# A change to a kernel

A Trainium2 kernel in raw Bass. Each change is traced through the code before it is run; then its result is given, and at the end why.

## The inputs

From the reference program:

~~~python
kernel_name = 'mk_decoder_preln_d2_seqx_r4_c01aa3'
~~~

The reference program's inputs, by name, type and shape:

~~~text
x: float32 [4, 1024, 256]
ctx_1024: float32 [4, 77, 256]
L0_attn_W_in: float32 [256, 1024]
L0_attn_conv_w: float32 [512, 4]
L0_attn_conv_b: float32 [512]
L0_attn_W_xproj: float32 [512, 48]
L0_attn_W_dt: float32 [16, 512]
L0_attn_b_dt: float32 [512]
L0_attn_A_log: float32 [512, 16]
L0_attn_D: float32 [512]
L0_attn_W_out: float32 [512, 256]
L0_ffn_router_w: float32 [256, 8]
L0_ffn_router_b: float32 [8]
L0_ffn_expert_w: float32 [8, 256, 256]
L0_ffn_expert_b: float32 [8, 256]
L1_attn_wq: float32 [256, 256]
L1_attn_wk: float32 [256, 256]
L1_attn_wv: float32 [256, 256]
L1_attn_wo: float32 [256, 256]
L1_xattn_Wq: float32 [256, 256]
L1_xattn_bq: float32 [256]
L1_xattn_Wk: float32 [256, 256]
L1_xattn_bk: float32 [256]
L1_xattn_Wv: float32 [256, 256]
L1_xattn_bv: float32 [256]
L1_xattn_Wo: float32 [256, 256]
L1_xattn_bo: float32 [256]
L1_ffn_wg: float32 [8, 256]
L1_ffn_bg: float32 [8]
L1_ffn_Wgate: float32 [8, 1024, 256]
L1_ffn_Wup: float32 [8, 1024, 256]
L1_ffn_Wdown: float32 [8, 256, 1024]
~~~

## The kernel

This version passes the check below. Parts that the changes do not touch are left out, as marked.

~~~python
from contextlib import ExitStack
import concourse.bass as bass
from concourse import mybir
import numpy as np
F32 = mybir.dt.float32
F32R = mybir.dt.float32r
BF16 = mybir.dt.bfloat16
I32 = mybir.dt.int32
U32 = mybir.dt.uint32
ALU = mybir.AluOpType
ACT = mybir.ActivationFunctionType
AX = mybir.AxisListType
P = 128
NB, SEQ, D = 4, 1024, 256
TOK = NB * SEQ
NT = TOK // P
KD = D // P
CH = 512
TC = CH // P
NCH = TOK // CH
# ... lines 21 to 32 left out
def after(eng, sem, i, per, k=None):
    eng.wait_ge(sem, i * per + (per if k is None else k))
def free(eng, sem, i, per, back=2):
    if not isinstance(i, int) or i >= back:
        eng.wait_ge(sem, (i - back + 1) * per)
def n_positive(n):
    return not isinstance(n, int) or n > 0
# ... lines 40 to 43 left out
        self.ident = self.sb(ctx, "ident", [P, P])
# ... lines 45 to 51 left out
    def sb(self, ctx, name, shape, dt=F32):
        return ctx.enter_context(self.nc.sbuf_tensor(name, shape, dt))
    def ps(self, ctx, name, shape, dt=F32):
        return ctx.enter_context(self.nc.psum_tensor(name, shape, dt))
    def sem(self, ctx, name):
        self.in_use.append(self.nc.alloc_semaphore(name=name))
        return self.in_use[-1]
# ... lines 59 to 63 left out
    def __init__(self, K, ctx, tag, heads_apart=False):
        nc = K.nc
        self.K, self.nc, self.heads_apart = K, nc, heads_apart
        sb = lambda n, s, d=F32: K.sb(ctx, f"{tag}_{n}", s, d)
# ... lines 68 to 74 left out
        sem = lambda n: K.sem(ctx, f"{tag}_{n}")
# ... lines 76 to 111 left out
    def scalar(self, eng, i, p, s_used=None, per_used=None):
# ... lines 113 to 119 left out
def load_and_constants(K):
    nc, io = K.nc, K.io
    with ExitStack() as c:
        s_x, s_c = K.sem(c, "ld_x"), K.sem(c, "ld_c")
# ... lines 124 to 136 left out
        def _(eng):
            eng.wait_ge(s_c, 1)
            nc.gpsimd.affine_select(out=K.ident[:, :], in_=K.ident[:, :], compare_op=ALU.not_equal, fill=1.0,
                                    base=0, pattern=[[-1, P]], channel_multiplier=1)
            nc.gpsimd.iota(K.iota8[:, :], pattern=[[1, 8]], base=0, channel_multiplier=0,
                           allow_small_or_imprecise_dtypes=True)
# ... lines 143 to 155 left out
def mamba(K):
    nc, io, R = K.nc, K.io, K.resid
    DI = io["mb_D"].shape[0]
    ME = DI // P
# ... lines 160 to 164 left out
    PAIRS = NST // 2
# ... lines 166 to 168 left out
    LAST = NCH - 1
    assert ME == TC == 4 and CPB == 2 and NCH > 2 and TAPS <= CH
    START = [("LN0", 0), ("LN1", 0), ("XC1", 0), ("XC2", 0), ("XC0", 0), ("XC3", 0), ("LN0", 1), ("LN1", 1),
# ... lines 172 to 183 left out
    with ExitStack() as c:
        sb = lambda n, s, d=F32: K.sb(c, f"mb_{n}", s, d)
        sem = lambda n: K.sem(c, f"mb_s_{n}")
# ... lines 187 to 215 left out
        s_w, s_in, s_x1, s_x2, s_a, s_set, s_diag, s_stats, s_mv, s_veps, s_rstd, s_xn = (
# ... lines 217 to 222 left out
        s_c = [sem(f"c{j}") for j in range(PAIRS)]
# ... lines 224 to 226 left out
        PLACE = {("LN0", 0): 6, ("LN1", 0): 0, ("XC1", 0): 1, ("XC2", 0): 2, ("XC0", 0): 3, ("XC3", 0): 4, ("LN0", 1): 5,
# ... lines 228 to 233 left out
        def bank_free(eng, name, ch):
            if (name, ch) not in START:
                eng.wait_ge(s_read, use(name, ch) - 1)
            else:
                before = [n for n in START[:START.index((name, ch))] if PLACE[n] == PLACE[name, ch]]
# ... lines 239 to 282 left out
        def step_sizes(eng, unit, ch, m):
            nth = ch * ME + m
# ... lines 285 to 295 left out
        def _(eng):
# ... lines 297 to 303 left out
            def moments(ch):
# ... lines 305 to 320 left out
            def scans(G):
# ... lines 322 to 324 left out
                if ch % 2 == 0:
                    eng.wait_ge(s_dec, 2 * G + 2)
                    both = lambda T: T[r][:, :, :].rearrange("p k t -> p (k t)")
# ... lines 328 to 424 left out
        def _(eng):
# ... lines 426 to 493 left out
            def rounded(ch, m):
                nth = ch * ME + m
# ... lines 496 to 501 left out
            def logarithm(ch, m):
                nth = ch * ME + m
# ... lines 504 to 617 left out
            def transpose(ch, k):
                if k == 0:
                    eng.wait_ge(s_xn, (ch + 1) * TC)
                bank_free(eng, f"LN{k}", ch)
                for t in range(TC):
                    last = nc.tensor.transpose(psum(f"LN{k}", ch)[:, t * P:(t + 1) * P], xn[:, t, k * P:(k + 1) * P], K.ident[:, :])
                last.then_inc(s_A, 1)
# ... lines 625 to 747 left out
        self.eng, self.sem, self.i, self.size, self.n = eng, sem, i, size, 0
# ... lines 749 to 759 left out
def _context_and_route(K, table):
    nc, io, R = K.nc, K.io, K.resid
    NE = io["t1_w"].shape[0]
    RB = 4
# ... lines 764 to 772 left out
    with ExitStack() as c:
        sb = lambda n, s, d=F32: K.sb(c, f"cr_{n}", s, d)
        sem = lambda n: K.sem(c, f"cr_{n}")
# ... lines 776 to 778 left out
        ones, before = sb("ones", [P, P]), sb("before", [P, P])
# ... lines 780 to 800 left out
        s_in, s_set, s_A, s_read, s_h, s_gelu, s_g, s_o, s_res, s_shift = (
# ... lines 802 to 807 left out
        s_out = [sem(f"out{q}") for q in range(RB)]
# ... lines 809 to 948 left out
        def _(eng):
# ... lines 950 to 964 left out
            def scatter(ch):
# ... lines 966 to 968 left out
                for t in range(TC):
                    nc.gpsimd.indirect_dma_start(K.h1_sorted, bass.IndirectOffsetOnAxis(ap=slot[q][:, t:t + 1], axis=0),
                                                 rows_[q][:, t, :], None).then_inc(s_out[q], 16)
# ... lines 972 to 978 left out
            nc.gpsimd.affine_select(out=before[:, :], in_=before[:, :], compare_op=ALU.is_ge, fill=0.0, base=-1,
                                    pattern=[[1, P]], channel_multiplier=-1).then_inc(s_set, 1)
# ... lines 981 to 988 left out
            for q in range(RB):
                eng.wait_ge(s_out[q], NCH // RB * 16 * TC)
        @block.scalar
        def _(eng):
# ... lines 993 to 997 left out
            def normalise(ch):
                q = ch % RB
                eng.wait_ge(s_shift, ch + 1)
                if ch >= RB:
                    eng.wait_ge(s_out[q], ch // RB * 16 * TC)
# ... lines 1003 to 1039 left out
        def _(eng):
# ... lines 1041 to 1086 left out
            eng.wait_ge(s_in, ALL_IN)
# ... lines 1088 to 1105 left out
def _expert_units(K, table):
    nc, io = K.nc, K.io
    NE = io["t1_w"].shape[0]
    BUFS = 4
    with ExitStack() as c:
        sb = lambda n, s, d=F32: K.sb(c, f"eu_{n}", s, d)
        sem = lambda n: K.sem(c, f"eu_{n}")
# ... lines 1113 to 1118 left out
        to = [sb(f"to{q}", [P, 2], U32) for q in range(BUFS)]
# ... lines 1120 to 1123 left out
        s_w, s_h, s_out = ([sem(f"{n}{q}") for q in range(BUFS)] for n in ("ws", "hs", "out"))
        s_in, s_set, s_mine, s_tp, s_hT, s_o, s_y, s_blank, s_meta = (
# ... lines 1126 to 1130 left out
        def _(eng):
            for i, n in enumerate(SLOTS1):
# ... lines 1133 to 1137 left out
                eng.dma_start(h[q][:, 0:n, :], K.h1_sorted[bass.ds(r, n * P), :].rearrange("(a p) d -> p a d", p=P)).then_inc(s_h[q], 16)
        @block.gpsimd
        def _(eng):
            nc.gpsimd.iota(number[:, :], pattern=[[0, 1]], base=0, channel_multiplier=1,
                           allow_small_or_imprecise_dtypes=True).then_inc(s_set, 1)
            nc.gpsimd.iota(aside[:, :, :], pattern=[[P, 2 * BUFS]], base=0, channel_multiplier=1,
                           allow_small_or_imprecise_dtypes=True).then_inc(s_set, 1)
            for i, n in enumerate(SLOTS1):
                q = i % BUFS
                eng.wait_ge(s_meta, i + 1)
                for a in range(n):
                    eng.wait_ge(s_y, upto[i] + a + 1)
                    nc.gpsimd.indirect_dma_start(K.y1_tokens, bass.IndirectOffsetOnAxis(ap=to[q][:, a:a + 1], axis=0),
                                                 y[q][:, a, :], None).then_inc(s_out[q], 16)
            for i in range(len(SLOTS1) - BUFS, len(SLOTS1)):
                eng.wait_ge(s_out[i % BUFS], written[i])
        @block.scalar
        def _(eng):
            eng.wait_ge(s_set, 3)
            eng.dma_start(b[0:NE, :], io["t1_b"]).then_inc(s_in, 16)
            for i in range(len(SLOTS1)):
# ... lines 1159 to 1162 left out
                eng.dma_start(w[q][:, :, :], io["t1_w"][bass.ds(x, 1), :, :].rearrange("a (k p) n -> p (a k) n", p=P)).then_inc(s_w[q], 16)
        @block.vector
        def _(eng):
# ... lines 1166 to 1168 left out
            def addresses(i):
                q, n = i % BUFS, SLOTS1[i]
                eng.wait_ge(s_h[q], 16 * (i // BUFS + 1))
                if i >= BUFS:
                    eng.wait_ge(s_out[q], written[i - BUFS])
# ... lines 1174 to 1192 left out
        def _(eng):
# ... lines 1194 to 1217 left out
            eng.wait_ge(s_in, 16)
# ... lines 1219 to 1223 left out
class SlotTable:
    def __init__(self, K, ctx, tag, twos, ones, ne, served=0):
        self.nc, self.twos, self.ones, self.ne, self.upto = K.nc, twos, ones, ne, twos + (ones + 1) // 2
        self.served = served
        sb = lambda n, shape: K.sb(ctx, f"{tag}_{n}", shape)
        self.region = sb("region", [P, ne])
        self.number, self.unit, self.base, self.count = sb("number", [P, 64]), sb("unit", [P, ne]), sb("base", [P, ne]), sb("count", [P, ne])
# ... lines 1231 to 1238 left out
    def numbers(self, eng):
        self.nc.gpsimd.iota(self.number[:, :], pattern=[[1, 64]], base=0, channel_multiplier=0,
                            allow_small_or_imprecise_dtypes=True).then_inc(self.s_number, 1)
# ... lines 1242 to 1300 left out
def self_attention(K):
    with ExitStack() as c:
        q_rows, k_rows = (K.sb(c, f"sa_{n}_rows", [P, NT // 2, 2, D]) for n in ("q", "k"))
        v_dram = K.nc.dram_tensor("sa_v_dram", [TOK, D], F32).ap()
        _project_qkv(K, q_rows, k_rows, v_dram)
        _attend(K, q_rows, k_rows, v_dram)
def _project_qkv(K, q_rows, k_rows, v_dram):
    nc, io = K.nc, K.io
    with ExitStack() as c:
        ln = LayerNormFront(K, c, "qk", heads_apart=True)
        sb = lambda n, s, d=F32: K.sb(c, f"qk_{n}", s, d)
        sem = lambda n: K.sem(c, f"qk_{n}")
        w = sb("w", [P, KD, 3, D])
        v_rows = [sb(f"v_rows{p}", [P, TC, D]) for p in range(2)]
# ... lines 1315 to 1317 left out
        s_in, s_mm, s_q, s_v = (sem(n) for n in ("in", "mm", "q", "v"))
        s_out = [sem(f"out{p}") for p in range(2)]
# ... lines 1320 to 1323 left out
        def _(eng):
            def gathered(i):
                src = K.y1_tokens[0:TOK, :].rearrange("(p t) d -> p t d", p=P)[:, i * TC:(i + 1) * TC, :]
                eng.dma_start(y[i][:, :, :], src).then_inc(s_y[i], 16)
            gathered(0)
            for n, name in enumerate(("sa_wqT", "sa_wkT", "sa_wvT")):
                eng.dma_start(w[:, :, n, :], io[name].rearrange("(k p) n -> p k n", p=P)).then_inc(s_in, 16)
# ... lines 1331 to 1344 stand in the diff
                row = K.resid[:, i * TC + t, :]
                nc.vector.scalar_tensor_tensor(row, y[i][:, t, :], K.gate[:, i * TC + t:i * TC + t + 1], row, ALU.mult, ALU.add).then_inc(s_add, 1)
            eng.wait_ge(s_add, TC * (i + 1))
        def front(i, p):
            return ([("vector", lambda eng: gather(eng, i, p)), ("vector", lambda eng: ln.statistics(eng, i, p)), ("gpsimd", lambda eng: ln.gpsimd(eng, i, p))],
                    [("vector", lambda eng: ln.normalise(eng, i, p))],
                    [("tensor", lambda eng: ln.tensor(eng, i, p)), ("scalar", lambda eng: ln.scalar(eng, i, p, s_mm, TC))])
        def project(i, p, t):
            n = i * TC + t
            def rows_of(rows_):
                return rows_[:, bass.ds(i * (TC // 2) + t // 2, 1), t % 2, :].rearrange("p a d -> p (a d)")
            def pe(eng):
                if t == 0:
                    after(eng, ln.s_xnT, i, KD)
                if t >= 2 or n_positive(i):
# ... lines 1360 to 1366 left out
                                            start=(k == 0), stop=(k == KD - 1))
                last.then_inc(s_mm, 1)
            def dve(eng):
                after(eng, s_mm, i, TC, t + 1)
                nc.vector.tensor_scalar(rows_of(q_rows), pQK[t % 2][:, 0, :], 0.25, None, ALU.mult).then_inc(s_q, 1)
# ... lines 1372 to 1378 stand in the diff
        def step(i, p, more=True):
            ahead = front(i + 1, 1 - p) if more else ([], [], [])
            tile = [project(i, p, t) for t in range(TC)]
            return [ahead[0], tile[0], ahead[1], tile[1], tile[2], ahead[2], tile[3]]
        def emit(name, eng):
# ... lines 1384 to 1396 left out
        def _(eng):
            eng.wait_ge(s_in, 48)
            emit("tensor", eng)
def _attend(K, q_rows, k_rows, v_dram):
    nc, io, R = K.nc, K.io, K.resid
    HD = 16
    C16 = D // HD
    ROWS = P // 2
    NPOS = ROWS * C16
    QB = NPOS // P
    RB = ROWS // QB
    NEG = -3e38
    HALF = NPOS // 2
    R32 = ROWS // 2
    TURN = 4
    NE = 5
    with ExitStack() as c:
        sb = lambda n, s, d=F32: K.sb(c, f"at_{n}", s, d)
# ... lines 1415 to 1426 stand in the diff
        qT = [sb(f"qT{p}", [P, 2, NPOS], F32R) for p in range(2)]
        kT = [sb(f"kT{p}", [P, 2, NPOS], F32R) for p in range(2)]
        nmrow = [sb(f"nmrow{p}", [P, NPOS], F32R) for p in range(2)]
        nmT = [sb(f"nmT{p}", [4 * QB, P], F32R) for p in range(2)]
        v = [sb(f"v{p}", [P, 2, QB, 32]) for p in range(TURN)]
        nm_of = sb("nm_of", [P, 2, 2, QB])
# ... lines 1433 to 1438 stand in the diff
        wei = sb("wei", [P, 2, C16 // 2, HD])
        weiT = sb("weiT", [P, 2, 2, ROWS])
        pF = [K.ps(c, f"at_pF{q}", [P, 512]) for q in range(2)]
        pS = [K.ps(c, f"at_pS{a}", [P, 512]) for a in range(2)]
        pE = [K.ps(c, f"at_pE{a}", [P, 512]) for a in range(2)]
        pO = [K.ps(c, f"at_pO{q}", [P, 512]) for q in range(2)]
        (s_in, s_c, s_m, s_ord, s_oT, s_half, s_hl, s_t, s_tA, s_tD, s_sc, s_max, s_nm, s_nmT, s_nmc, s_st, s_ex, s_fix, s_pv,
         s_ob, s_bk, s_tot, s_inv, s_wei, s_wT, s_wTc, s_f, s_res) = (sem(n) for n in (
# ... lines 1447 to 1453 stand in the diff
        row_of = lambda T, i: flat(T[:, bass.ds(i, 1), :])
        side = lambda a: slice(a * ROWS, (a + 1) * ROWS)
        S_PARTS = [(qb, w0, min((qb + 1) * P, w0 + 512)) for qb in range(QB) for w0 in range(0, (qb + 1) * P, 512)]
        NSP = len(S_PARTS)
        S_SIZES = [3, 3, 2, 3, 3, 3, 3, 2, 2]
        S_ORDER, extra, count = [], 1, [0, 0]
        for size in S_SIZES:
            for a in [1, 0] + [extra] * (size - 2):
                S_ORDER.append((count[a], a))
                count[a] += 1
            extra = 1 - extra if size % 2 else extra
        NS = len(S_ORDER)
        assert NS == 2 * NSP and count == [NSP, NSP]
        S_AT = [sum(S_SIZES[:n]) for n in range(len(S_SIZES) + 1)]
# ... lines 1468 to 1475 left out
        LAST = {(hf, acc_of(hf, kb)): (hf, kb) for s in SLOTS for hf, kb in s}
        FIRST = {}
        for s in SLOTS:
            for hf, kb in s:
                FIRST.setdefault((hf, acc_of(hf, kb)), (hf, kb))
        BY_ACT, BY_DVE = [0, 1, 2, 4, 5, 6], [3, 7]
        def turned(eng, pair, g):
            if g in BY_ACT:
# ... lines 1484 to 1493 stand in the diff
                eng.wait_ge(s_nmc, 2 * pair - 1)
            elif g == 1 and (not isinstance(pair, int) or pair >= 2):
                eng.wait_ge(s_res, 2 * pair - 3)
            elif g == 1 and pair == 1:
                turned(eng, 0, 7)
            for cc in range(4):
                part = qk_hl[:, lo + cc, w, :, :, :, :].rearrange("p a x y d -> p (a x y d)").bitcast(F32)
                last = nc.tensor.transpose(bank[:, cc * P:(cc + 1) * P], part, K.ident[:, :])
            last.then_inc(s_t, 1)
        def turn(eng, copy, pair, b, g, signal):
            w, lo, bank = g // 4, 4 * (g % 4), pF[g % 2]
            if g in (0, 3) and (not isinstance(pair, int) or pair >= 2):
                eng.wait_ge(s_st, 2 * NG * (2 * pair - 2))
            eng.wait_ge(s_t, 8 * pair + g + 1)
            if w == 0:
                copy(qT[b][:, :, :].rearrange("x h (b c r) -> x c (h b) r", c=C16, r=RB)[:, lo:lo + 4, :, :],
                     bank[:, :].rearrange("x (c k r) -> x c k r", c=4, r=RB)).then_inc(signal, 1)
# ... lines 1511 to 1516 stand in the diff
            diag = w1 == (qb + 1) * P
            b, h = x // 2 % 2, x % 2
            if k == 0 and h == 0:
# ... lines 1520 to 1541 stand in the diff
            if n_positive(t):
                eng.wait_ge(s_nmT, t)
            nc.vector.tensor_tensor(nm[:, :, :], nm_of[:, 0, :, :], nm_of[:, 1, :, :], ALU.min).then_inc(s_nm, 1)
            eng.wait_ge(s_nm, 3 * t + 1)
            nc.vector.tensor_copy(nm_hl[:, :, 0, :], nm[:, :, :]).then_inc(s_nm, 1)
            eng.wait_ge(s_nm, 3 * t + 2)
            nc.vector.tensor_tensor(nm_hl[:, :, 1, :], nm[:, :, :], nm_hl[:, :, 0, :].bitcast(F32), ALU.subtract).then_inc(s_nm, 1)
        def pe_max(eng, t):
# ... lines 1550 to 1554 left out
            nc.tensor.transpose(pF[0][0:4 * QB, 0:P], nm_hl[:, :, :, :].rearrange("p a x b -> p (a x b)").bitcast(F32),
                                K.ident[:, :]).then_inc(s_nmT, 1)
        def act_max(eng, t, x):
            eng.wait_ge(s_nmT, t + 1)
            nc.scalar.copy(nmT[x % 2][:, :], pF[0][0:4 * QB, 0:P]).then_inc(s_nmc, 1)
        def sp_max(eng, t, x):
# ... lines 1561 to 1563 left out
            for a in range(2):
                eng.dma_start(nmrow[x % 2][a * ROWS:a * ROWS + 2, :].bitcast(F32).rearrange("x (b q) -> x b q", q=P),
                              nmT[x % 2][a * 2 * QB:(a + 1) * 2 * QB, :].bitcast(F32)).then_inc(s_row[x % 2], 16)
        def sp_v(eng, t, x):
            if not isinstance(t, int) or t >= TURN:
                eng.wait_ge(s_pv, NG * (t - TURN + 1))
            for a in range(2):
                src = v_dram[bass.ds(t * P + a * ROWS, ROWS), :].rearrange("(kb r) (c d) -> (r c) kb d", r=RB, d=HD)
                eng.dma_start(v[x % TURN][:, a, :, 0:HD], src).then_inc(s_v[x % TURN], 16)
        def pe_exponent(eng, t, x, g, a):
# ... lines 1574 to 1576 left out
            if g or n_positive(t):
# ... lines 1578 to 1583 left out
            for n, (at, w, kb, q0) in enumerate(parts):
                nc.tensor.matmul(pE[a][:, at:at + w], kT[b][side(a), h, kb * P:(kb + 1) * P], qT[b][side(a), h, q0:q0 + w],
                                 start=(n == 0), stop=False, skip_group_check=True)
            for n, (at, w, kb, q0) in enumerate(parts):
                last = nc.tensor.matmul(pE[a][:, at:at + w], two_ones[side(a), :], nmrow[h][side(a), q0:q0 + w],
                                        start=False, stop=n == len(parts) - 1, skip_group_check=True)
            last.then_inc(s_st, 1)
        def act_exponent(eng, t, g, a):
            eng.wait_ge(s_st, t * 2 * NG + 2 * g + a + 1)
            if a == 0 and (g >= NE or n_positive(t)):
                back = g - NE if g >= NE else max(x for x in range(NG) if x % NE == g) - NG
                eng.wait_ge(s_pv, t * NG + back + 1)
            nc.scalar.activation(e[g % NE][:, a, :], pE[a][:, :], ACT.Exp).then_inc(s_ex, 1)
        def pool_keep(eng, t, g):
            eng.wait_ge(s_ex, t * 2 * NG + 2 * g + 2)
            at = 0
            for hf, kb in SLOTS[g]:
                block = e[g % NE][:, :, at:at + P].rearrange("k a (c r) -> k a c r", r=RB)
# ... lines 1602 to 1616 stand in the diff
        def pe_product(eng, t, x, use, g):
            if g == 0:
                eng.wait_ge(s_v[x % TURN], 32 * use + 32)
                if n_positive(t):
                    eng.wait_ge(s_ob, 2 * t)
# ... lines 1622 to 1625 left out
            for hf, kb in SLOTS[g]:
                w = width(hf, kb)
                for a in range(2):
                    acc = acc_of(hf, kb)
                    j = 2 * a + acc
                    first, final = FIRST[hf, acc] == (hf, kb), LAST[hf, acc] == (hf, kb)
                    last = nc.tensor.matmul(pO[hf][32 * j:32 * j + 32, HALF - w:HALF], v[x % TURN][:, a, kb, :],
                                            e[g % NE][:, a, at:at + w], start=first, stop=final, skip_group_check=True)
                    if first and w < HALF:
                        last = nc.tensor.matmul(pO[hf][32 * j:32 * j + 32, 0:HALF - w], zero_bf[:, :],
                                                ident_bf[:, 0:HALF - w], start=False, stop=True, skip_group_check=True)
                at += w
            last.then_inc(s_pv, 1)
        def left(f):
            return (o_sb[:, :, f, :].rearrange("x c (b r) -> x c b r", r=RB),
                    pO[f][:, :].rearrange("x (b c r) -> x c b r", c=C16, r=RB))
        def act_left(eng, t):
            eng.wait_ge(s_pv, NG * t + NG)
            if n_positive(t):
# ... lines 1645 to 1652 left out
        def dve_total(eng, t, half):
            back = pF[half][:, :].rearrange("p (k n d) -> p k d n", n=2, d=32)[:, :, 0:HD + 1, :]
            eng.wait_ge(s_bk, 2 * t + half + 1)
            nc.vector.tensor_reduce(total[:, 4 * half:4 * half + 4, :, :].rearrange("p c a d -> p (c a) d"), back,
                                    axis=AX.X, op=ALU.add).then_inc(s_tot, 1)
        def dve_divide(eng, t):
# ... lines 1659 to 1661 left out
            nc.vector.reciprocal(inv[:, :, :], total[:, :, :, HD]).then_inc(s_inv, 1)
# ... lines 1663 to 1665 left out
            nc.vector.tensor_tensor(wei[:, :, :, :].rearrange("p a c d -> p c a d"), total[:, :, :, 0:HD],
                                    inv[:, :, :].unsqueeze(3).to_broadcast([P, C16 // 2, 2, HD]), ALU.mult).then_inc(s_wei, 1)
# ... lines 1668 to 1672 left out
        def act_wei(eng, t):
# ... lines 1674 to 1676 left out
            nc.scalar.copy(weiT[:, :, :, :].rearrange("p c a r -> p a c r"),
                           pF[1][:, 0:D].rearrange("p (a c r) -> p a c r", a=2, c=2)).then_inc(s_wTc, 1)
# ... lines 1679 to 1684 left out
        def dve_add(eng, t):
            eng.wait_ge(s_f, t + 1)
            row = row_of(R, t)
            nc.vector.tensor_tensor(row, row, pF[1][:, D:2 * D], ALU.add).then_inc(s_res, 1)
        def dve_stats(eng, t):
            eng.wait_ge(s_res, t + 1)
            if t >= 2:
                eng.wait_ge(s_moments, t - 1)
            nc.vector.bn_stats(stats[:, t % 2, :], row_of(R, t)).then_inc(s_bn, 1)
        def dve_moments(eng, t):
            eng.wait_ge(s_bn, t + 1)
            nc.vector.bn_aggr(K.cross.moments[:, t, :], stats[:, t % 2, :]).then_inc(s_moments, 1)
        def tensor(eng, i, x, use, pair, before=True, nxt=True, far=True):
            turns = far and x % 2 == 0
            def group(g):
                ahead = 1 if g < 6 else 2
                on = nxt if g < 6 else far
                base = S_AT[g + 3] if g < 6 else S_AT[g - 6]
# ... lines 1703 to 1763 left out
        def scalar(eng, i, x, pair, before=True, nxt=True, far=True):
# ... lines 1765 to 1777 left out
        def vector(eng, i, x, pair, before=True, nxt=True, far=True):
            turns = far and x % 2 == 0
            def scores(g, lo, hi):
                ahead = 1 if g < 6 else 2
                if nxt if g < 6 else far:
                    base = S_AT[g + 3] if g < 6 else S_AT[g - 6]
# ... lines 1784 to 1805 left out
            if before:
# ... lines 1807 to 1809 left out
            if before:
                dve_stats(eng, i - 1)
        def gpsimd(eng, i, x, pair, splits=True):
            split = lambda lo, hi: [pool_split(eng, pair, n) for n in range(lo, hi) if splits]
# ... lines 1814 to 1829 left out
        def sync(eng, i, x, nxt=True, far=True):
            if far:
                sp_v(eng, i + 2, x + 2)
            if nxt:
                sp_max(eng, i + 1, x + 1)
        FULL = 2
        flags = lambda i: dict(nxt=i + 1 < NT, far=i + 2 < NT)
# ... lines 1837 to 1852 stand in the diff
            for i in range(FULL, NT):
                fill_rows(K, eng, K.h_sorted, i - FULL, NT - FULL, s_blanks)
                sync(eng, i, i, **flags(i))
                if 8 <= i < 8 + 3 * CrossConstants.PARTS and i % 3 == 2:
                    K.cross.load(eng, (i - 8) // 3, s_cross)
            eng.wait_ge(s_blanks, 16 * (NT - FULL))
# ... lines 1859 to 1895 stand in the diff
                dve_score(eng, 0, k)
            dve_max_parts(eng, 0)
            for k in range(HEAD):
                dve_score(eng, 1, k)
            for i in range(NT):
                vector(eng, i, i, i // 2 + 1, before=i > 0, **flags(i))
# ... lines 1902 to 1907 left out
        def _(eng):
            for g in BY_ACT:
                turn(eng, nc.scalar.copy, 0, 0, g, s_tA)
            act_max(eng, 0, 0)
            for i in range(NT):
                scalar(eng, i, i, i // 2 + 1, before=i > 0, **flags(i))
            act_left(eng, NT - 1)
# ... lines 1915 to 1931 stand in the diff
                tensor(eng, i, i, i // TURN, i // 2 + 1, before=i > 0, **flags(i))
            pe_product(eng, NT - 1, NT - 1, (NT - 1) // TURN, NG - 1)
            eng.wait_ge(s_ob, 2 * NT)
            eng.wait_ge(s_tot, 2 * NT - 2)
# ... lines 1936 to 1940 left out
class CrossConstants:
    PARTS = 5
    def __init__(self, K, ctx):
        sb = lambda n, shape: K.sb(ctx, f"xc_{n}", shape)
        NE = K.io["t2_router"].shape[1]
        self.moments = sb("moments", [P, NT, 2])
# ... lines 1947 to 1951 left out
    def load(self, eng, part, s_cross):
        io = self.io
        def start(dst, src):
            self.loads += 1
            eng.dma_start(dst, src).then_inc(s_cross, 16)
        def matrix(dst, name):
            start(dst[:, :, :], io[name].rearrange("(k p) n -> p k n", p=P))
        if part == 0:
            for k in range(KD):
                start(self.ctxT[:, k, :, :], io["ctxT"][:, k * P:(k + 1) * P, :].rearrange("b p s -> p b s"))
        elif part == 1:
# ... lines 1963 to 1974 left out
def fill_rows(K, eng, sorted_, part, parts, s_fill):
    rows = sorted_.shape[0] // P
    lo, hi = part * rows // parts, (part + 1) * rows // parts
    dst = sorted_.rearrange("(p a) d -> p a d", p=P)[:, lo:hi, :]
    eng.dma_start(dst, K.blank[:, :].unsqueeze(1).to_broadcast([P, hi - lo, ROW])).then_inc(s_fill, 16)
# ... lines 1980 to 1992 left out
def _cross_attention(K, table, load_weights):
    nc, io, R = K.nc, K.io, K.resid
    HD = 16
    NH = D // HD
    HM = P // HD
    NE = io["t2_router"].shape[1]
    SCALE = float(HD) ** -0.5
    RB = 4
    DRAIN = 42
    CLOSER = 2
    def chunk_at(n, lag, first=0):
        last = NCH - 1
# ... lines 2005 to 2020 left out
    with ExitStack() as c:
        sb = lambda n, s, d=F32: K.sb(c, f"xa_{n}", s, d)
        sem = lambda n: K.sem(c, f"xa_{n}")
# ... lines 2024 to 2028 left out
        ones, before = sb("ones", [P, P]), sb("before", [P, P])
        ktwo = sb("ktwo", [P, KD, NB, 2, CTX])
        v = sb("v", [CTX, NB, HM, 2, 2 * HD])
        qT = [sb(f"qT{q}", [P, KD, CH]) for q in range(2)]
        top = sb("top", [P, NH])
        e = [sb(f"e{q}", [P, NH, CTX]) for q in range(3)]
        kT = e[2][:, 0:KD * NB, :].rearrange("p (k b) s -> p k b s", b=NB)
# ... lines 2036 to 2054 left out
        pS = K.ps(c, "xa_pS", [P, 4, 512])
        pT = [K.ps(c, f"xa_pT{q}", [P, CH]) for q in range(2)]
        pM, pO = K.ps(c, "xa_pM", [P, 512]), K.ps(c, "xa_pO", [P, 512])
        s_in, s_set, s_kT, s_kTc, s_kp, s_vp, s_vc = (sem(n) for n in ("in", "set", "kTp", "kTc", "kp", "vp", "vc"))
# ... lines 2059 to 2061 left out
        s_best, s_index, s_f, s_behind, s_e2, s_whole, s_w0, s_row, s_chosen, s_pairs, s_sofar = (
            sem(n) for n in ("best", "index", "f", "behind", "e2", "whole", "w0", "row", "chosen", "pairs", "sofar"))
        s_picked, s_slotf, s_slot, s_meta, s_table = (sem(n) for n in ("picked", "slotf", "slot", "meta", "table"))
        s_zero, s_bo, s_logit, s_home = sem("zero"), sem("bos"), sem("logits"), sem("home")
        s_out = [sem(f"out{q}") for q in range(RB)]
# ... lines 2067 to 2070 left out
        def _(eng):
            eng.dma_start(bv[:, :], io["xa_bv"].partition_broadcast(P)).then_inc(s_in, 16)
            eng.dma_start(bo[:, :], io["xa_bo"].partition_broadcast(P)).then_inc(s_in, 16)
# ... lines 2074 to 2080 left out
        def _(eng):
# ... lines 2082 to 2086 left out
            def moments(ch):
# ... lines 2088 to 2099 left out
            def largest(n):
# ... lines 2101 to 2103 left out
                nc.vector.tensor_reduce(of_group(top), scores, axis=AX.X, op=ALU.max).then_inc(s_top, 1)
            def subtract(n):
# ... lines 2106 to 2108 left out
                nc.vector.tensor_tensor(e[n % 3][:, :, :].rearrange("p (r x) s -> p r x s", r=4), scores,
                                        of_group(top).unsqueeze(3).to_broadcast([P, 4, 4, CTX]), ALU.subtract).then_inc(s_sub, 1)
            def sums(n):
# ... lines 2112 to 2114 left out
                nc.vector.tensor_reduce(total[:, :], e[n % 3][:, :, :], axis=AX.X, op=ALU.add).then_inc(s_tot, 1)
# ... lines 2116 to 2125 left out
            def normalise(ch):
                q = ch % RB
                eng.wait_ge(s_rs, ch + 1)
                if ch >= RB:
                    eng.wait_ge(s_out[q], ch // RB * 16 * TC * TOP)
                for t in range(TC):
                    nc.vector.tensor_scalar(rows_[q][:, t, 0:D], R[:, ch * TC + t, :], mv[:, t, 0:1], rstd[:, t:t + 1],
                                            ALU.subtract, ALU.mult).then_inc(s_rows, 1)
# ... lines 2134 to 2144 left out
            def numbers(ch):
                eng.wait_ge(s_index, (ch + 1) * TC)
                nc.vector.tensor_copy(index_f[:, :, :], index[:, :, 0:TOP]).then_inc(s_f, 1)
                nc.vector.tensor_tensor(behind[:, :], best[:, :, 1], best[:, :, 0], ALU.subtract).then_inc(s_behind, 1)
# ... lines 2149 to 2168 left out
            def shares(ch):
# ... lines 2170 to 2179 left out
                nc.vector.scalar_tensor_tensor(rows_[q][:, :, D + 1], e2[:, :], 1.0, rows_[q][:, :, D], ALU.subtract, ALU.mult).then_inc(s_row, 1)
# ... lines 2181 to 2185 left out
            def slots_of(ch):
                eng.wait_ge(s_picked, ch + 1)
                nc.vector.tensor_reduce(slot_f[:, :, :], picked[:, :, :, :], axis=AX.X, op=ALU.add).then_inc(s_slotf, 1)
            def whole_slots(ch):
                eng.wait_ge(s_slotf, ch + 1)
                if ch >= RB:
                    eng.wait_ge(s_out[ch % RB], ch // RB * 16 * TC * TOP)
                nc.vector.tensor_copy(slot[ch % RB][:, :, :], slot_f[:, :, :]).then_inc(s_slot, 1)
# ... lines 2194 to 2201 left out
            nc.vector.memset(before[:, :], 1.0).then_inc(s_set, 1)
            nc.vector.memset(sofar[0][:, 0, :], 0.0).then_inc(s_zero, 1)
            eng.wait_ge(s_rs0, 1)
            for t in range(TC):
                nc.vector.tensor_scalar(xn[:, t, :], R[:, t, :], moments0[:, t, 0:1], rstd0[:, t:t + 1], ALU.subtract, ALU.mult).then_inc(s_xn, 1)
            nc.vector.memset(v[:, :, :, :, :], 0.0)
            eng.wait_ge(s_set, 5)
            nc.vector.tensor_reduce(own2[:, :], own[:, :].rearrange("p (r a) -> p a r", a=2), axis=AX.X, op=ALU.add).then_inc(s_set, 1)
            eng.wait_ge(s_set, 6)
            for m in range(KD):
                eng.wait_ge(s_kTc, m + 1)
                for a in range(2):
                    nc.vector.tensor_scalar(ktwo[:, m, :, a, :], kT[:, m, :, :], own2[:, a:a + 1], None, ALU.mult).then_inc(s_kp, 1)
# ... lines 2215 to 2220 left out
            for n in range(DRAIN):
# ... lines 2222 to 2224 left out
                if n == 0:
                    eng.wait_ge(s_in, 32)
# ... lines 2227 to 2270 left out
        def _(eng):
# ... lines 2272 to 2281 left out
            def normalise(ch):
                eng.wait_ge(s_rs0, 2)
                eng.wait_ge(s_A, NTH["LN1", ch - 1] + 1)
                for t in range(TC):
                    tile = ch * TC + t
                    nc.gpsimd.tensor_scalar(xn[:, t, :], R[:, tile, :], moments0[:, tile, 0:1], rstd0[:, tile:tile + 1],
                                            ALU.subtract, ALU.mult).then_inc(s_xn, 1)
# ... lines 2289 to 2302 left out
            nc.gpsimd.affine_select(out=before[:, :], in_=before[:, :], compare_op=ALU.is_ge, fill=0.0, base=-1,
                                    pattern=[[1, P]], channel_multiplier=-1).then_inc(s_set, 1)
# ... lines 2305 to 2308 left out
            nc.gpsimd.affine_select(out=own[:, :], in_=own[:, :], compare_op=ALU.is_ge, fill=0.0, base=0,
                                    pattern=[[-HD, HM]], channel_multiplier=1).then_inc(s_set, 1)
            eng.wait_ge(s_set, 4)
            nc.gpsimd.affine_select(out=own[:, :], in_=own[:, :], compare_op=ALU.is_ge, fill=0.0, base=HD - 1,
                                    pattern=[[HD, HM]], channel_multiplier=-1).then_inc(s_set, 1)
# ... lines 2314 to 2419 left out
        def _(eng):
# ... lines 2421 to 2424 left out
            def scores(n):
# ... lines 2426 to 2430 left out
                for m in range(KD):
                    for r in range(4):
                        part = slice(32 * r, 32 * r + 32)
# ... lines 2434 to 2541 left out
def _expert_slots(K, table, weights, s_w, load_weights):
# ... lines 2543 to 2547 left out
    LAST = len(SLOTS) - 1
    with ExitStack() as c:
        sb = lambda n, s, d=F32: K.sb(c, f"et_{n}", s, d)
        sem = lambda n: K.sem(c, f"et_{n}")
# ... lines 2552 to 2559 left out
        other, to = [sb(f"other{q}", [P, 2]) for q in range(2)], [sb(f"to{q}", [P, 2], U32) for q in range(2)]
# ... lines 2561 to 2568 left out
        s_out = [sem(f"out{q}") for q in range(2)]
        pC = K.ps(c, "et_pC", [P, 512])
        s_tp, s_hT, s_gu, s_silu, s_m, s_o, s_y, s_second, s_share, s_missed, s_below, s_count, s_other, s_blank, s_set, s_meta = (
# ... lines 2572 to 2594 left out
        def _(eng):
            nc.gpsimd.iota(row[:, :], pattern=[[0, 2]], base=0, channel_multiplier=1, allow_small_or_imprecise_dtypes=True)
            nc.gpsimd.iota(unpaid[:, :], pattern=[[0, 1]], base=P - 1 - TOK, channel_multiplier=-1, allow_small_or_imprecise_dtypes=True)
            nc.gpsimd.iota(down_from[:, :], pattern=[[-1, P]], base=P - 1, channel_multiplier=0,
                           allow_small_or_imprecise_dtypes=True).then_inc(s_set, 1)
# ... lines 2600 to 2663 left out
            def transpose(i):
                q, w = i % 2, SLOTS[i]
                eng.wait_ge(s_h[q], (i // 2) * 16 + 16)
                if i > 0:
                    eng.wait_ge(s_hT, i)
                for k in range(KD):
                    for a in range(w):
                        last = nc.tensor.transpose(pT[:, k, a * P:(a + 1) * P], h[q][:, a, k * P:(k + 1) * P], K.ident[:, :])
                last.then_inc(s_tp, 1)
# ... lines 2673 to 2719 left out
        K = Kernel(nc, ctx, io)
# ... lines 2721 to 2724 left out
        K.cross = CrossConstants(K, ctx)
# ... lines 2726 to 2760 left out
~~~

## The check

Each version is built for the chip and then run in the instruction-level simulator with its race detector on. The run must end, and the outputs must be finite and agree with the reference within bounds. A version can fail by a data race, a semaphore race, a deadlock, NaN or inf, wrong values, a read of memory that it has not written, or a refusal by the build. The simulator fills memory that was never written with NaN and refuses most reads of bytes that still belong to an earlier tile.

## Change 1, to the kernel above

~~~diff
--- before.py
+++ after.py
@@ -1331,14 +1331,15 @@
             def tail(i, p):
                 after(eng, s_v, i, TC)
                 for t in range(TC):
-                    of_pair = v_dram[bass.ds(i * CH + (t // 2) * 2 * P, 2 * P), :].rearrange("(h a r) d -> a h r d", h=2, a=2)
-                    eng.dma_start(of_pair[t % 2], v_rows[p][:, t, :]).then_inc(s_out[p], 16)
+                    for h in range(2):
+                        first = i * CH + (t // 2) * 2 * P + h * P + t % 2 * (P // 2)
+                        eng.dma_start(v_dram[first:first + P // 2, :], v_rows[p][h * (P // 2):(h + 1) * (P // 2), t, :]).then_inc(s_out[p], 16)
             for i in range(1, NCH):
                 gathered(i)
             for i in range(NCH):
                 tail(i, i % 2)
             for p in range(2):
-                eng.wait_ge(s_out[p], 16 * TC * (NCH // 2))
+                eng.wait_ge(s_out[p], 32 * TC * (NCH // 2))
         def gather(eng, i, p):
             eng.wait_ge(s_y[i], 16)
             for t in range(TC):
@@ -1372,7 +1373,7 @@
                 nc.vector.tensor_copy(rows_of(k_rows), pQK[t % 2][:, 1, :]).then_inc(s_q, 1)
             def act(eng):
                 if t == 0 and i >= 2:
-                    eng.wait_ge(s_out[p], (i // 2) * (16 * TC))
+                    eng.wait_ge(s_out[p], (i // 2) * (32 * TC))
                 after(eng, s_mm, i, TC, t + 1)
                 nc.scalar.copy(v_rows[p][:, t, :], pV[t % 2][:, :]).then_inc(s_v, 1)
             return [("tensor", pe), ("vector", dve), ("scalar", act)]
@@ -1415,12 +1416,10 @@
         sem = lambda n: K.sem(c, f"at_{n}")
         wo = sb("wo", [P, KD, D])
         ident_bf = sb("ident_bf", [P, P], BF16)
-        after_bf = sb("after_bf", [P, P], BF16)
         ident_half = sb("ident_half", [P, 2, P], BF16)
         after_half = sb("after_half", [P, 2, P], BF16)
         zero_bf = sb("zero_bf", [P, 32], BF16)
-        order_row = sb("order_row", [P, P])
-        order_col = sb("order_col", [P, 1])
+        order_col = sb("order_col", [P, 2])
         number_row = sb("number_row", [P, P])
         two_ones = sb("two_ones", [P, P], F32R)
         qk_hl = sb("qk_hl", [P, C16, 2, 2, 2, 2, HD], F32R)
@@ -1433,6 +1432,7 @@
         nm = sb("nm", [P, 2, QB])
         nm_hl = sb("nm_hl", [P, 2, 2, QB], F32R)
         e = [sb(f"e{g}", [P, 2, 512]) for g in range(NE)]
+        order_row = [e[0][:, 0, h * P:(h + 1) * P] for h in range(2)]
         o_sb = sb("o_sb", [P, C16, 2, R32])
         total = sb("total", [P, C16 // 2, 2, HD + 1])
         inv = sb("inv", [P, C16 // 2, 2])
@@ -1447,7 +1447,7 @@
              "in", "c", "m", "ord", "ordT", "half", "hl", "t", "tA", "tD", "sc", "max", "nms", "nmTs", "nmc", "st", "ex", "fix", "pv",
              "ob", "bk", "tot", "invs", "weis", "wT", "wTc", "f", "res"))
         s_row, s_blanks = [sem(f"row{p}") for p in range(2)], sem("blanks")
-        s_cross, s_bn, s_moments = sem("cross"), sem("bn"), sem("moments")
+        s_cross, s_bn, s_moments, s_const, s_hlk = sem("cross"), sem("bn"), sem("moments"), sem("const"), sem("hlk")
         stats = sb("stats", [P, 2, 6])
         s_v = [sem(f"v{p}s") for p in range(TURN)]
         flat = lambda a: a.rearrange("p a d -> p (a d)")
@@ -1484,10 +1484,14 @@
                 eng.wait_ge(s_tA, pair * len(BY_ACT) + BY_ACT.index(g) + 1)
             else:
                 eng.wait_ge(s_tD, pair * len(BY_DVE) + BY_DVE.index(g) + 1)
+        def splits_to(pair, n):
+            return n + 1 + (8 * pair - 4 if pair else 0)
         def pe_turn(eng, pair, g):
             w, lo, bank = g // 4, 4 * (g % 4), pF[g % 2]
-            if g % 4 == 0:
-                eng.wait_ge(s_hl, 8 * pair + 4 + g)
+            if g == 4 and pair == 0:
+                eng.wait_ge(s_hlk, 4)
+            elif g % 4 == 0:
+                eng.wait_ge(s_hl, splits_to(pair, 3 + g))
             if g >= 2:
                 turned(eng, pair, g - 2)
             elif g == 0 and n_positive(pair):
@@ -1511,6 +1515,10 @@
             else:
                 copy(kT[b][:, :, :].rearrange("x h (r c) -> x (h r) c", c=C16)[:, :, lo:lo + 4],
                      bank[:, :].rearrange("x (c k) -> x k c", c=4)).then_inc(signal, 1)
+        def score_bank(t, k):
+            a = S_ORDER[k][1]
+            nth = len([x for x in range(k) if S_ORDER[x][1] == a])
+            return (pE if t == 0 and nth % 2 else pS)[a]
         def pe_score(eng, t, x, pair, k):
             n, a = S_ORDER[k]
             qb, w0, w1 = S_PARTS[n]
@@ -1520,22 +1528,25 @@
                 turned(eng, pair, 6)
                 turned(eng, pair, 7)
             before = [x for x in range(k) if S_ORDER[x][1] == a]
-            if before:
+            if t == 0 and len(before) >= 2:
+                eng.wait_ge(s_max, before[-2] + 1)
+            elif t > 0 and before:
                 eng.wait_ge(s_max, t * NS + before[-1] + 1)
             elif n_positive(t):
                 eng.wait_ge(s_max, (t - 1) * NS + max(x for x in range(NS) if S_ORDER[x][1] == a) + 1)
-            last = nc.tensor.matmul(pS[a][:, 0:w1 - w0], qT[b][side(a), h, qb * P:(qb + 1) * P], kT[b][side(a), h, w0:w1],
+            out = score_bank(t, k)
+            last = nc.tensor.matmul(out[:, 0:w1 - w0], qT[b][side(a), h, qb * P:(qb + 1) * P], kT[b][side(a), h, w0:w1],
                                     start=True, stop=not diag)
             if diag:
                 for h in range(2):
-                    last = nc.tensor.matmul(pS[a][:, w1 - w0 - P:w1 - w0], ident_half[side(a), h, :], after_half[side(a), h, :],
+                    last = nc.tensor.matmul(out[:, w1 - w0 - P:w1 - w0], ident_half[side(a), h, :], after_half[side(a), h, :],
                                             start=False, stop=h == 1)
             last.then_inc(s_sc, 1)
         def dve_score(eng, t, k):
             n, a = S_ORDER[k]
             qb, w0, w1 = S_PARTS[n]
             eng.wait_ge(s_sc, t * NS + k + 1)
-            nc.vector.tensor_reduce(nm_of[:, w0 // 512, a, qb:qb + 1], pS[a][:, 0:w1 - w0], axis=AX.X,
+            nc.vector.tensor_reduce(nm_of[:, w0 // 512, a, qb:qb + 1], score_bank(t, k)[:, 0:w1 - w0], axis=AX.X,
                                     op=ALU.max, negate=True).then_inc(s_max, 1)
         def dve_max_parts(eng, t):
             eng.wait_ge(s_max, t * NS + NS)
@@ -1602,15 +1613,25 @@
                 nc.gpsimd.affine_select(out=block, in_=block, compare_op=ALU.is_ge, fill=0.0, base=0,
                                         pattern=[[0, 2], [1, C16], [C16, RB]], channel_multiplier=-1).then_inc(s_fix, 1)
                 at += width(hf, kb)
-        def pool_split(eng, pair, n):
+        def split_parts(pair, n):
             w, lo, a = n // 4, n // 2 % 2, n % 2
             both = (q_rows, k_rows)[w][:, bass.ds(pair, 1), a, :].rearrange("p o (c d) -> p (o c) d", d=HD
                                                                            ).unsqueeze(2).to_broadcast([P, C16, 2, HD])
             part = lambda x: (qk_hl[:, :, 0, a, :, x, :], qk_hl[:, :, 1, a, x, :, :])[w]
-            if n == 0 and n_positive(pair):
+            return both, part, lo
+        def dve_split(eng, n):
+            both, part, lo = split_parts(0, n)
+            if lo:
+                eng.wait_ge(s_hlk, n - 5)
+                nc.vector.tensor_tensor(part(1), both, part(0).bitcast(F32), ALU.subtract).then_inc(s_hlk, 1)
+            else:
+                nc.vector.tensor_copy(part(0), both).then_inc(s_hlk, 1)
+        def pool_split(eng, pair, n):
+            both, part, lo = split_parts(pair, n)
+            if n == 0 and pair > 0:
                 eng.wait_ge(s_t, 8 * pair)
             if lo:
-                eng.wait_ge(s_hl, 8 * pair + n - 1)
+                eng.wait_ge(s_hl, splits_to(pair, n - 2))
                 nc.gpsimd.tensor_tensor(part(1), both, part(0).bitcast(F32), ALU.subtract).then_inc(s_hl, 1)
             else:
                 nc.gpsimd.tensor_copy(part(0), both).then_inc(s_hl, 1)
@@ -1837,16 +1858,12 @@
         block = c.enter_context(nc.Block())
         @block.sync
         def _(eng):
+            for t in range(2):
+                sp_v(eng, t, t)
             for k, rows_ in enumerate(io["sa_woT"].rearrange("(cp k d) n -> k cp d n", k=2, d=HD)[k] for k in range(2)):
                 for cp in range(C16 // 2):
                     eng.dma_start(wo[cp * HD:(cp + 1) * HD, k, :], rows_[cp]).then_inc(s_in, 16)
-            eng.wait_ge(s_m, 3)
-            for h in range(2):
-                for a in range(2):
-                    eng.dma_start(ident_half[side(a), h, :], ident_bf[side(h), :]).then_inc(s_half, 16)
-                    eng.dma_start(after_half[side(a), h, :], after_bf[side(h), :]).then_inc(s_half, 16)
-            for t in range(2):
-                sp_v(eng, t, t)
+            eng.wait_ge(s_c, 2)
             sp_max(eng, 0, 0)
             for i in range(FULL):
                 sync(eng, i, i)
@@ -1859,37 +1876,42 @@
             eng.wait_ge(s_cross, 16 * K.cross.loads)
         @block.gpsimd
         def _(eng):
-            nc.gpsimd.iota(order_row[:, :].rearrange("p (c r) -> p c r", r=RB), pattern=[[1, C16], [C16, RB]], base=0,
-                           channel_multiplier=0, allow_small_or_imprecise_dtypes=True).then_inc(s_ord, 1)
+            for h in range(2):
+                nc.gpsimd.iota(order_row[h].rearrange("p (a c r) -> p a c r", a=2, r=RB), pattern=[[0, 2], [1, ROWS // RB], [C16, RB]],
+                               base=h * (ROWS // RB), channel_multiplier=0, allow_small_or_imprecise_dtypes=True).then_inc(s_ord, 1)
             nc.gpsimd.iota(number_row[:, :], pattern=[[1, P]], base=0, channel_multiplier=0,
                            allow_small_or_imprecise_dtypes=True).then_inc(s_ord, 1)
-            eng.wait_ge(s_c, 1)
+            for n in range(4):
+                pool_split(eng, 0, n)
             nc.gpsimd.tensor_copy(ident_bf[:, :], K.ident[:, :]).then_inc(s_m, 1)
-            for pair in range(2):
-                for n in range(8):
-                    pool_split(eng, pair, n)
+            for p in range(TURN):
+                nc.gpsimd.memset(v[p][:, :, :, HD:HD + 1], 1.0)
+                nc.gpsimd.memset(v[p][:, :, :, HD + 1:32], 0.0)
+            for p in range(2):
+                nc.gpsimd.memset(nmrow[p][:, :].bitcast(F32), 0.0).then_inc(s_c, 1)
+            for n in range(8):
+                pool_split(eng, 1, n)
             for i in range(NT):
                 gpsimd(eng, i, i, i // 2 + 2, splits=i // 2 + 2 < NT // 2)
         @block.vector
         def _(eng):
+            for n in range(4, 8):
+                dve_split(eng, n)
+            nc.vector.memset(ident_half[:, :, :], 0.0).then_inc(s_const, 1)
+            eng.wait_ge(s_oT, 2)
+            nc.vector.tensor_copy(order_col[:, :], pF[0][:, 0:2 * P].rearrange("p (h x) -> p h x", h=2)[:, :, 0]).then_inc(s_const, 1)
+            eng.wait_ge(s_const, 2)
+            eng.wait_ge(s_ord, 3)
+            for h in range(2):
+                nc.vector.tensor_scalar(after_half[:, h, :], number_row[:, :], order_col[:, h:h + 1], NEG, ALU.is_gt, ALU.mult).then_inc(s_half, 1)
+                for a in range(2):
+                    nc.vector.tensor_copy(ident_half[side(a), h, side(h)], K.ident[side(a), side(a)]).then_inc(s_half, 1)
             nc.vector.memset(zero_bf[:, :], 0.0)
             nc.vector.memset(nm_of[:, :, :, :], -NEG)
-            nc.vector.memset(two_ones[:, :].bitcast(F32), 0.0)
-            eng.drain().then_inc(s_c, 1)
-            eng.wait_ge(s_c, 1)
+            nc.vector.memset(two_ones[:, :].bitcast(F32), 0.0).then_inc(s_const, 1)
+            eng.wait_ge(s_const, 3)
             for a in range(2):
-                nc.vector.memset(two_ones[a * ROWS:a * ROWS + 2, :].bitcast(F32), 1.0)
-            for p in range(2):
-                nc.vector.memset(nmrow[p][:, :].bitcast(F32), 0.0)
-            for p in range(TURN):
-                nc.vector.memset(v[p][:, :, :, HD:HD + 1], 1.0)
-                nc.vector.memset(v[p][:, :, :, HD + 1:32], 0.0)
-            eng.drain().then_inc(s_c, 1)
-            eng.wait_ge(s_oT, 1)
-            eng.wait_ge(s_ord, 2)
-            nc.vector.tensor_copy(order_col[:, :], pF[0][:, 0:1]).then_inc(s_m, 1)
-            eng.wait_ge(s_m, 2)
-            nc.vector.tensor_scalar(after_bf[:, :], number_row[:, :], order_col[:, 0:1], NEG, ALU.is_gt, ALU.mult).then_inc(s_m, 1)
+                nc.vector.memset(two_ones[a * ROWS:a * ROWS + 2, :].bitcast(F32), 1.0).then_inc(s_const, 1)
             turn(eng, nc.vector.tensor_copy, 0, 0, 3, s_tD)
             turn(eng, nc.vector.tensor_copy, 0, 0, 7, s_tD)
             for k in range(NS):
@@ -1915,17 +1937,20 @@
             act_wei(eng, NT - 1)
         @block.tensor
         def _(eng):
-            eng.wait_ge(s_ord, 1)
-            nc.tensor.transpose(pF[0][:, 0:P], order_row[:, :], K.ident[:, :]).then_inc(s_oT, 1)
-            eng.wait_ge(s_in, 16 * C16)
-            eng.wait_ge(s_half, 16 * 8)
-            eng.wait_ge(s_c, 2)
-            eng.wait_ge(s_m, 3)
+            for h in range(2):
+                eng.wait_ge(s_ord, h + 1)
+                nc.tensor.transpose(pF[0][:, h * P:(h + 1) * P], order_row[h], K.ident[:, :]).then_inc(s_oT, 1)
+            eng.wait_ge(s_const, 2)
             for g in range(8):
                 pe_turn(eng, 0, g)
+            eng.wait_ge(s_half, 6)
+            eng.wait_ge(s_const, 5)
             for k in range(NS):
                 pe_score(eng, 0, 0, 0, k)
             pe_max(eng, 0)
+            eng.wait_ge(s_in, 16 * C16)
+            eng.wait_ge(s_c, 2)
+            eng.wait_ge(s_m, 1)
             for k in range(HEAD):
                 pe_score(eng, 1, 1, 0, k)
             for i in range(NT):
~~~

### Trace

1. The diff in order.
 - `tail`: one two-block DMA per `t` becomes two 64-partition DMAs; `s_out` totals double, in `act` too.
 - Allocations: `after_bf` goes, `order_col` becomes [P,2], `order_row` becomes two views of `e[0]`, and `s_const` and `s_hlk` are new.
 - `splits_to` and `pe_turn`: new thresholds on `s_hl`, with `s_hlk` for the first k turn.
 - `score_bank`: t=0 alternates `pS[a]` and `pE[a]`; waits on `s_max` change.
 - `dve_split` takes n=4..7 of pair 0; `pool_split` keeps the rest.
 - Sync: `sp_v` moves first, the half-matrix DMAs go, and a wait on `s_c` 2 is added.
 - GpSimd: new iotas, and it takes the memsets of `v` and `nmrow`. Vector builds the halves. The tensor prologue's waits are reordered.

2. `tail` addresses. The old view put partition h*64+r of tile `t` at row i*512+(t//2)*256+h*128+(t%2)*64+r. The new `first` for i=0, t=3, h=1 is 256+128+64=448, covering 448..511; the old formula gives the same. At i=7, t=3, h=1 the range ends at row 4095, inside TOK=4096. Each chunk raises `s_out[p]` by 8*16=128. `act` at i=2 waits for 128, which is all of tail(0); tail(2) cannot issue before `s_v` of chunk 2. At i=7 it waits for 384, after chunks 1, 3 and 5. The final wait is 32*4*4=512, four chunks. The counts are exact.

3. Does `order_row` hold the right order? The old value at c*8+r was c+16r, with c up to 15. The new row h, position a*64+c*8+r, holds 8h+c+16r with c up to 7. The old `after_half[side(a), h]` was row h*64+x of `after_bf`, whose c is 8h+x//8. For h=1, x=10 both give 9+32=41. Transposition puts this down the partitions, and column 0 of each 128-column half of `pF[0]` gives `order_col[:, h]`. The two 128-column outputs fit one bank.

4. Is `e[0]` safe as scratch? Pool writes it and raises `s_ord`; PE waits for h+1 before each transpose. The next writer is `act_exponent`, which waits on `s_st`, raised by later PE matmuls. The Trainium skill's TensorE page says matmuls complete in program order, so both reads are finished. The writes are F32, the dtype of `e`.

5. Who orders `pF[0]` between DVE's read and `pe_turn(0,0)`? DVE raises `s_const` to 1 at the `ident_half` memset and to 2 at the `order_col` copy, itself behind `s_oT` 2. PE waits for `s_const` 2 before any turn. This replaces `s_m` 3.

6. `ident_half`. The old row a*64+x had its one at column h*64+x. The new copy places the 64x64 diagonal block `K.ident[side(a), side(a)]` at columns `side(h)`, with zeros elsewhere from the memset. The wait for `s_const` 2 separates memset and copies. `after_half` waits for `s_ord` 3, so `number_row` is present. `s_half` gets 3 per h, total 6, which PE awaits before any score. BF16 output and -3e38 are as the old tile held.

7. Split counts. Pool on pair 0: n=0..3 raise `s_hl` to 4; n=2 waits 1, n=3 waits 2. `pe_turn(0,0)` waits `splits_to(0,3)`=4. DVE: n=4,5 raise `s_hlk` to 2; n=6 waits 1, n=7 waits 2, total 4, which g=4 awaits. Pair 1: n=0 completes at 5, n=2 waits 5, n=6 waits `splits_to(1,4)`=9; turns wait 8 and 12. Pair 15: the base is 116, g=4 waits 124=4+8*15. All agree with what pool has posted.

8. Can DVE and pool collide in `qk_hl`? Pair 0 uses index w=1 for DVE and w=0 for pool, disjoint bytes. Pool's pair 1 writes w=1 only after `s_t` 8; PE reached that after `s_hlk` 4, so DVE's writes and PE's reads both precede it. Shapes are [P,16,2,16] on both sides. Both operands are in SBUF, legal for either engine.

9. Score banks. At t=0, for side a, nth 0 uses `pS`, 1 uses `pE`, 2 uses `pS` again. From nth 2, PE waits `s_max >= before[-2]+1`. DVE posts k+1 after score k, so that is exactly the read of the same bank. The order starts (1,0,1,...): k=2 with a=1 goes to `pE[1]` and needs no wait, as nothing used it in this block. Nth 2 waits for k=0, `s_max` 1. At t=1, side a's first score waits for the last t=0 read of side a, including reads of `pE[a]`.

10. Could `pe_exponent(0, g=0)` overwrite `pE[a]` during a DVE read? Its own wait is skipped for g=0, t=0. The t=1 HEAD scores precede it on PE; HEAD's definition is left out. `nmrow` for t=0 also derives from `dve_max_parts`, which waits for NS reads; the wait lines of `pe_exponent` that tie it in are left out. The value chain needs every score.

11. `v` and `nmrow`. `sp_v(0)` and `sp_v(1)` may now overlap pool's memsets. The DMA writes `0:HD`; the memsets write `HD:HD+1` and `HD+1:32`: disjoint bytes. The DMA page of the Trainium skill mentions read-modify-write below 512 B; these 64-byte runs lie beside the memset bytes, which leaves a small doubt, though no shared byte is addressed. `v_dram` was drained by the final `s_out` waits. Both `nmrow` memsets are complete at `s_c` 2, before `sp_max`, and pool's `v` memsets precede them in the queue. PE waits `s_c` 2 before products.

12. Removed drains. `zero_bf` and `nm_of` memsets carry no increment, but the `two_ones` memset behind them posts `s_const` 3. The Trainium skill calls this queue strict FIFO. The ones rows wait for 3 and post 4 and 5; PE waits 5. `ident_bf` is covered by `s_m` 1, and `wo` by `s_in` before the product loop.

13. Is there a cycle? Pool's iotas need nothing; PE's transposes need them; DVE needs `s_oT`; PE turns need `s_const` 2 and the splits. Turn 5 needs DVE turn 3, whose predecessors wait only on `s_oT`, `s_ord` and `s_const`. Pool's pair 1 needs `s_t` 8, and its `s_c` posts come earlier. The chain is acyclic.

14. Weighing: no certain fault emerges. The riskiest new access is the t=0 use of `pE`, closed inside the scores by `before[-2]+1` and afterwards by the t=1 waits and the maximum chain. The `v` DMA beside the memsets is next, closed by disjoint slices. The forecast is a pass.

Verdict before the run: it passes the check (chance of passing: 87 in 100).

### Result

The version passed the check. It also gave the right result on a Trainium2 chip.

## Why change 1 passed

A near version failed with a semaphore race:

~~~text
SemaphoreRace: Activation (I-10809) waits for semaphore $177 qk_out0 >= 64, which can be met by SP (I-10406) (incremented it to 16), SP (I-10407) (incremented it to 32), SP (I-10408) (incremented it to 48), SP (I-10409) (incremented it to 64) and also by SP (I-10410) (incremented it to 80), SP (I-10411) (incremented it to 96), SP (I-10412) (incremented it to 112), SP (I-10413) (incremented it to 128): on hardware the wait may pass after either.
~~~

From that version to this one:

~~~diff
--- before.py
+++ after.py
@@ -1374,5 +1374,5 @@
             def act(eng):
                 if t == 0 and i >= 2:
-                    eng.wait_ge(s_out[p], (i // 2) * (16 * TC))
+                    eng.wait_ge(s_out[p], (i // 2) * (32 * TC))
                 after(eng, s_mm, i, TC, t + 1)
                 nc.scalar.copy(v_rows[p][:, t, :], pV[t % 2][:, :]).then_inc(s_v, 1)
@@ -1864,4 +1864,5 @@
                 for cp in range(C16 // 2):
                     eng.dma_start(wo[cp * HD:(cp + 1) * HD, k, :], rows_[cp]).then_inc(s_in, 16)
+            eng.wait_ge(s_c, 2)
             sp_max(eng, 0, 0)
             for i in range(FULL):
~~~

The easiest place to break is the reuse of `v_rows[p]` in `_project_qkv`. `tail` now issues two DMAs per `t`, each adding 16 to `s_out[p]`, so a chunk adds 2 * 4 * 16 = 128. `act` overwrites `v_rows[p]` two chunks later, and `eng.wait_ge(s_out[p], (i // 2) * (32 * TC))` asks for 128 at i=2: the whole of chunk 0. Chunk 2 cannot add to that total first, since its DMAs wait on `s_v` from the copies behind this wait.

The near version kept `16 * TC`. Its message names `qk_out0 >= 64` on Activation and eight SP increments, I-10406 to I-10413, running from 16 to 128: the eight DMAs of chunk 0. With all eight in flight, 64 can be made up from completions of any of them, so copies could overwrite rows still being read. The deciding rule is in the message, and the Trainium skill's DMA page agrees: an intermediate value does not tell which bytes have landed.

The other differing line, `eng.wait_ge(s_c, 2)` before `sp_max`, orders GpSimd's `nmrow` memsets before the DMA into `nmrow`. The message does not concern it; without it a data race is likely, not run on its own.

The trace in hindsight. Step 2 decided it: 128 per chunk, waits of 128 and 384, and a final 512 all recount correctly. Step 11 also names the order that `s_c` 2 gives before `sp_max`.

Step 13 is false in "whose predecessors wait only on `s_oT`, `s_ord` and `s_const`": `dve_split` for n=6 and n=7 also waits for `s_hlk` 1 and 2. Vector's own n=4 and n=5 post those earlier, so no cycle follows.

Step 10 rested on left-out lines, HEAD and the waits of `pe_exponent`; the pass settles that doubt for the simulator. Step 11's doubt about small runs beside the memset bytes drew no simulator complaint; the chip run gave the right result, which does not prove every timing.

To carry over. When one DMA is split into several on the same semaphore, recompute every wait on it, both the final drain and the buffer-reuse wait in the other engine, so that each asks for the full total of all DMAs whose increments are ordered neither after the wait nor after the increments that it counts.
